# Query-tile hand-off at the attention group boundary: split evacuation of the last query chunk, earlier first scores, and moved weight-split work

A Trainium2 kernel in raw Bass, reviewed for correctness before it was run.

## The reference

~~~python
import numpy as np
import jax
import jax.numpy as jnp
def _softmax(x, axis=-1):
    return jax.nn.softmax(x, axis=axis)
def _gelu(x):
    return jax.nn.gelu(x, approximate=True)
def _silu(x):
    return jax.nn.silu(x)
def _sigmoid(x):
    return jax.nn.sigmoid(x)
def _layernorm(x, axis=-1, eps=1e-05):
    m = jnp.mean(x, axis=axis, keepdims=True)
    v = jnp.var(x, axis=axis, keepdims=True)
    return (x - m) / jnp.sqrt(v + eps)
def _scatter_add(tgt, idx, src, axis=0):
    return tgt.at[idx].add(src)
def _segment_sum(src, seg, n):
    return jax.ops.segment_sum(src, seg, n)
kernel_name = 'mk_decoder_preln_d1_seqx_r2_3ebc81'
def setup_inputs(seed: int=0):
    np.random.seed(seed)
    _w = jnp.asarray
    def _rec_inputs():
        import jax
        import jax.numpy as jnp
        _rk = jax.random.key(seed)
        x = -0.0002928 + 1 * jax.random.normal(jax.random.fold_in(_rk, 1), (4, 2048, 512), jnp.float32)
        _lenS = 2048 - jax.random.randint(jax.random.fold_in(_rk, 7), (4,), 0, max(1, 2048 // 4) + 1, jnp.int32)
        _lenS2 = 77 - jax.random.randint(jax.random.fold_in(_rk, 8), (4,), 0, max(1, 77 // 4) + 1, jnp.int32)
        _ctx_1024P = jax.random.normal(jax.random.fold_in(_rk, 11), (4, 16, 512), jnp.float32)
        _ctx_1024c = jax.random.dirichlet(jax.random.fold_in(_rk, 511), 0.3 * jnp.ones((16,), jnp.float32), (4, 77))
        _ctx_1024t = jnp.einsum('bsk,bkd->bsd', _ctx_1024c, _ctx_1024P)
        _ctx_1024t = _ctx_1024t * jax.lax.rsqrt(jnp.mean(jnp.square(_ctx_1024t)) + 1e-12) * 0.953939
        ctx_1024 = 4.13588e-05 + 0.999923 * (_ctx_1024t + 0.3 * jax.random.normal(jax.random.fold_in(_rk, 611), (4, 77, 512), jnp.float32))
        return (x, ctx_1024)
    x, ctx_1024 = _rec_inputs()
    def _L0_attn_setup():
        import math
        import jax, jax.numpy as jnp
        import numpy as np
        from numpy.linalg import eigh
        H_STATE = 64
        N_FEAT = 512
        P_BLOCKS = N_FEAT // H_STATE
        DT_MIN, DT_MAX = (0.001, 0.1)
        def make_DPLR_HiPPO(N):
            Pv = np.sqrt(1 + 2 * np.arange(N))
            A = Pv[:, None] * Pv[None, :]
            A = -(np.tril(A) - np.diag(np.arange(N)))
            Plr = np.sqrt(np.arange(N) + 0.5)
            S = A + Plr[:, None] * Plr[None, :]
            S_diag = np.diagonal(S)
            Lambda_real = np.mean(S_diag) * np.ones_like(S_diag)
            Lambda_imag, V = eigh(S * -1j)
            return (Lambda_real + 1j * Lambda_imag, V)
        key = jax.random.key(seed)
        k_x, k_dt = jax.random.split(key)
        T, B = (1024, 8)
        xs = jax.random.normal(k_x, (T, B, N_FEAT), dtype=jnp.float32)
        Lambda, V = make_DPLR_HiPPO(H_STATE)
        log_Lambda_real = jnp.log(-jnp.asarray(Lambda.real, dtype=jnp.float32))
        Lambda_imag = jnp.asarray(Lambda.imag, dtype=jnp.float32)
        V = jnp.asarray(V, dtype=jnp.complex64)
        Vinv = jnp.conj(V).T
        log_dt = jax.random.uniform(k_dt, (H_STATE,), dtype=jnp.float32) * (math.log(DT_MAX) - math.log(DT_MIN) + math.log(DT_MIN))
        return {'xs': xs, 'log_dt': log_dt, 'log_Lambda_real': log_Lambda_real, 'Lambda_imag': Lambda_imag, 'V': V, 'Vinv': Vinv}
    _L0_attn_all = _L0_attn_setup()
    _L0_attn_in = {k: v for k, v in _L0_attn_all.items() if k in ('log_dt', 'log_Lambda_real', 'Lambda_imag', 'V', 'Vinv')}
    del _L0_attn_all
    def _L0_xattn_setup():
        import jax, jax.numpy as jnp
        import numpy as np
        D_MODEL = 512
        N_HEADS = 16
        D_HEAD = D_MODEL // N_HEADS
        key = jax.random.key(seed)
        ks = jax.random.split(key, 6)
        query = jax.random.normal(ks[0], (2, 1024, D_MODEL), dtype=jnp.float32)
        context = jax.random.normal(ks[1], (2, 2048, D_MODEL), dtype=jnp.float32)
        s = 1.0 / np.sqrt(D_MODEL)
        Wq = jax.random.normal(ks[2], (D_MODEL, D_MODEL), dtype=jnp.float32) * s
        Wk = jax.random.normal(ks[3], (D_MODEL, D_MODEL), dtype=jnp.float32) * s
        Wv = jax.random.normal(ks[4], (D_MODEL, D_MODEL), dtype=jnp.float32) * s
        Wo = jax.random.normal(ks[5], (D_MODEL, D_MODEL), dtype=jnp.float32) * s
        return {'query': query, 'context': context, 'Wq': Wq, 'Wk': Wk, 'Wv': Wv, 'Wo': Wo}
    _L0_xattn_all = _L0_xattn_setup()
    _L0_xattn_in = {k: v for k, v in _L0_xattn_all.items() if k in ('Wq', 'Wk', 'Wv', 'Wo')}
    del _L0_xattn_all
    def _L0_ffn_setup():
        import jax, jax.numpy as jnp
        import numpy as np
        D_MODEL = 512
        EXPANSION = 4
        D_HIDDEN = D_MODEL * EXPANSION
        NUM_STAGES = int(np.log2(D_HIDDEN))
        def butterfly(y, weights, dim):
            lead = y.shape[:-1]
            for stage in range(weights.shape[0]):
                s = 2 ** stage
                nb = dim // (2 * s)
                yr = y.reshape(*lead, nb, 2, s)
                a = yr[..., 0, :]
                b = yr[..., 1, :]
                w = weights[stage].reshape(nb, s, 2, 2)
                na = w[..., 0, 0] * a + w[..., 0, 1] * b
                nb2 = w[..., 1, 0] * a + w[..., 1, 1] * b
                y = jnp.stack([na, nb2], axis=-2).reshape(*lead, dim)
            return y
        key = jax.random.key(seed)
        ks = jax.random.split(key, 6)
        B, S = (4, 1024)
        x = jax.random.normal(ks[0], (B, S, D_MODEL), jnp.float32)
        W_exp = jax.random.normal(ks[1], (D_MODEL, D_HIDDEN), jnp.float32) * 0.02
        b_exp = jnp.zeros((D_HIDDEN,), jnp.float32)
        up_weights = jax.random.normal(ks[2], (NUM_STAGES, D_HIDDEN // 2, 2, 2), jnp.float32) * 0.02
        up_bias = jnp.zeros((D_HIDDEN,), jnp.float32)
        down_weights = jax.random.normal(ks[3], (NUM_STAGES, D_HIDDEN // 2, 2, 2), jnp.float32) * 0.02
        W_con = jax.random.normal(ks[4], (D_HIDDEN, D_MODEL), jnp.float32) * 0.02
        b_con = jnp.zeros((D_MODEL,), jnp.float32)
        down_bias = jnp.zeros((D_MODEL,), jnp.float32)
        return dict(x=x, W_exp=W_exp, b_exp=b_exp, up_weights=up_weights, up_bias=up_bias, down_weights=down_weights, W_con=W_con, b_con=b_con, down_bias=down_bias)
    _L0_ffn_all = _L0_ffn_setup()
    _L0_ffn_in = {k: v for k, v in _L0_ffn_all.items() if k in ('W_exp', 'b_exp', 'up_weights', 'up_bias', 'down_weights', 'W_con', 'b_con', 'down_bias')}
    del _L0_ffn_all
    return {'x': x, 'ctx_1024': ctx_1024, 'L0_attn_log_dt': _L0_attn_in['log_dt'], 'L0_attn_log_Lambda_real': _L0_attn_in['log_Lambda_real'], 'L0_attn_Lambda_imag': _L0_attn_in['Lambda_imag'], 'L0_attn_V': _L0_attn_in['V'], 'L0_attn_Vinv': _L0_attn_in['Vinv'], 'L0_xattn_Wq': _L0_xattn_in['Wq'], 'L0_xattn_Wk': _L0_xattn_in['Wk'], 'L0_xattn_Wv': _L0_xattn_in['Wv'], 'L0_xattn_Wo': _L0_xattn_in['Wo'], 'L0_ffn_W_exp': _L0_ffn_in['W_exp'], 'L0_ffn_b_exp': _L0_ffn_in['b_exp'], 'L0_ffn_up_weights': _L0_ffn_in['up_weights'], 'L0_ffn_up_bias': _L0_ffn_in['up_bias'], 'L0_ffn_down_weights': _L0_ffn_in['down_weights'], 'L0_ffn_W_con': _L0_ffn_in['W_con'], 'L0_ffn_b_con': _L0_ffn_in['b_con'], 'L0_ffn_down_bias': _L0_ffn_in['down_bias']}
def reference(x, ctx_1024, L0_attn_log_dt, L0_attn_log_Lambda_real, L0_attn_Lambda_imag, L0_attn_V, L0_attn_Vinv, L0_xattn_Wq, L0_xattn_Wk, L0_xattn_Wv, L0_xattn_Wo, L0_ffn_W_exp, L0_ffn_b_exp, L0_ffn_up_weights, L0_ffn_up_bias, L0_ffn_down_weights, L0_ffn_W_con, L0_ffn_b_con, L0_ffn_down_bias):
    import jax
    import jax.numpy as jnp
    def _L0_attn_ref(xs, log_dt, log_Lambda_real, Lambda_imag, V, Vinv):
        import math
        import jax, jax.numpy as jnp
        import numpy as np
        from numpy.linalg import eigh
        H_STATE = 64
        N_FEAT = 512
        P_BLOCKS = N_FEAT // H_STATE
        DT_MIN, DT_MAX = (0.001, 0.1)
        def make_DPLR_HiPPO(N):
            Pv = np.sqrt(1 + 2 * np.arange(N))
            A = Pv[:, None] * Pv[None, :]
            A = -(np.tril(A) - np.diag(np.arange(N)))
            Plr = np.sqrt(np.arange(N) + 0.5)
            S = A + Plr[:, None] * Plr[None, :]
            S_diag = np.diagonal(S)
            Lambda_real = np.mean(S_diag) * np.ones_like(S_diag)
            Lambda_imag, V = eigh(S * -1j)
            return (Lambda_real + 1j * Lambda_imag, V)
        T, B = (xs.shape[0], xs.shape[1])
        shape = xs.shape
        x = xs.reshape(T, B, P_BLOCKS, H_STATE).astype(jnp.complex64)
        dt = jnp.exp(log_dt)
        Lambda_real = -jnp.exp(log_Lambda_real)
        A = jnp.exp((Lambda_real + 1j * Lambda_imag) * dt)
        Vinv_dt = Vinv * dt[:, None]
        u = jnp.einsum('hk,tbpk->tbph', Vinv_dt, x)
        def step(z, u_t):
            y = A * z + u_t
            z_new = jnp.einsum('hk,bpk->bph', V, y)
            return (z_new, z_new)
        z0 = jnp.zeros((B, P_BLOCKS, H_STATE), dtype=jnp.complex64)
        _, ys = jax.lax.scan(step, z0, u)
        return 2.0 * ys.real.reshape(shape)
    def _L0_xattn_ref(query, context, Wq, Wk, Wv, Wo):
        import jax, jax.numpy as jnp
        import numpy as np
        D_MODEL = 512
        N_HEADS = 16
        D_HEAD = D_MODEL // N_HEADS
        B, T_q, D = query.shape
        T_c = context.shape[1]
        Q = (query @ Wq.T).reshape(B, T_q, N_HEADS, D_HEAD)
        K = (context @ Wk.T).reshape(B, T_c, N_HEADS, D_HEAD)
        V = (context @ Wv.T).reshape(B, T_c, N_HEADS, D_HEAD)
        scale = jnp.sqrt(jnp.asarray(D_HEAD, dtype=query.dtype))
        scores = jnp.einsum('bqhd,bkhd->bhqk', Q, K) / scale
        attn = jax.nn.softmax(scores, axis=-1)
        out = jnp.einsum('bhqk,bkhd->bqhd', attn, V).reshape(B, T_q, D)
        return out @ Wo.T
    def _L0_ffn_ref(x, W_exp, b_exp, up_weights, up_bias, down_weights, W_con, b_con, down_bias):
        import jax, jax.numpy as jnp
        import numpy as np
        D_MODEL = 512
        EXPANSION = 4
        D_HIDDEN = D_MODEL * EXPANSION
        NUM_STAGES = int(np.log2(D_HIDDEN))
        def butterfly(y, weights, dim):
            lead = y.shape[:-1]
            for stage in range(weights.shape[0]):
                s = 2 ** stage
                nb = dim // (2 * s)
                yr = y.reshape(*lead, nb, 2, s)
                a = yr[..., 0, :]
                b = yr[..., 1, :]
                w = weights[stage].reshape(nb, s, 2, 2)
                na = w[..., 0, 0] * a + w[..., 0, 1] * b
                nb2 = w[..., 1, 0] * a + w[..., 1, 1] * b
                y = jnp.stack([na, nb2], axis=-2).reshape(*lead, dim)
            return y
        h = jnp.einsum('bsd,dh->bsh', x, W_exp) + b_exp
        h = butterfly(h, up_weights, D_HIDDEN)
        h = jax.nn.gelu(h + up_bias, approximate=False)
        h = butterfly(h, down_weights, D_HIDDEN)
        y = jnp.einsum('bsh,hd->bsd', h, W_con) + b_con
        return y + down_bias
    x = x + _L0_attn_ref(_layernorm(x, axis=-1), L0_attn_log_dt, L0_attn_log_Lambda_real, L0_attn_Lambda_imag, L0_attn_V, L0_attn_Vinv)
    x = x + _L0_xattn_ref(_layernorm(x, axis=-1), ctx_1024, L0_xattn_Wq, L0_xattn_Wk, L0_xattn_Wv, L0_xattn_Wo)
    x = x + _L0_ffn_ref(_layernorm(x, axis=-1), L0_ffn_W_exp, L0_ffn_b_exp, L0_ffn_up_weights, L0_ffn_up_bias, L0_ffn_down_weights, L0_ffn_W_con, L0_ffn_b_con, L0_ffn_down_bias)
    return x
_drawn_inputs = setup_inputs
def setup_inputs(seed=0):
    import zlib
    import numpy as np
    out = dict(_drawn_inputs(seed))
    spreads = {'L0_attn_log_Lambda_real': (-0.6931471824645996, 0.6),
     'L0_ffn_b_exp': (0.0, 0.1),
     'L0_ffn_up_bias': (0.0, 0.1),
     'L0_ffn_b_con': (0.0, 0.1),
     'L0_ffn_down_bias': (0.0, 0.1)}
    factors = {}
    for name, (base, spread) in spreads.items():
        noise = np.random.default_rng([zlib.crc32(name.encode()), seed]).standard_normal(out[name].shape)
        drawn = base * np.exp(spread * noise) if base else spread * noise
        out[name] = jnp.asarray(drawn.astype(out[name].dtype))
    for name, factor in factors.items():
        out[name] = (out[name] * factor).astype(out[name].dtype)
    return out
~~~

## The kernel before

This version passed the check below.

Parts that the change does not touch are left out, as marked.

~~~python
import concourse.bass as bass
from concourse import mybir
from contextlib import ExitStack
import math
def decoder_layer(nc, x, ctxT, log_dt, log_re, lam_im, vt, vinv, wqT, wkT, wvT, woT, wexpT, bexp, upbias,
                  lo_up, lo_dn, hi_up, hi_dn, wcon, bcon, dbias, ident_in, out):
    F32, F32R, I32 = mybir.dt.float32, mybir.dt.float32r, mybir.dt.int32
    ALU = mybir.AluOpType
    ACT = mybir.ActivationFunctionType
    AX = mybir.AxisListType
    P = 128
    NB, S, D = x.shape
    HS = vt.shape[0]
    L = ctxT.shape[2] // x.shape[0]
    HID = wexpT.shape[0]
    NH = 16
    HD = D // NH
    KC = D // P
    HPC = P // HD
    CK = HPC * L
    LP = L + L % 2
    KT = CK - 2 * P
    KB = P // 2
    KU = KB + 2
    CKP = 2 * P + KU
    VW = [2 * HD, HPC * HD, HPC * HD]
    V_AT = [0, VW[0], VW[0] + VW[1], sum(VW)]
    assert 2 * L <= P + L and 2 * P < CK <= 2 * P + KB
    MC = HID // P
    LOS = 7
    HIS = 4
    LOW = lo_up.shape[1]
    GT = 512
    LG = P // MC
    XS = 5
    STAGES = 8
    T = GT // P
    NG = NB * S // GT
    GB = S // GT
    EPS = 1e-5
    SCALE = 1.0 / math.sqrt(HD)
    MAGIC = 1.5 * 2.0 ** 23
    C1, C2 = 6.28125, 0.001934051513671875
    C3 = 2 * math.pi - C1 - C2
    PI_CLAMP = 3.1415925
    LN2_HI, LN2_LO = 0.693145751953125, 1.428606765330187e-06
    EXP_SERIES = [1.0 / math.factorial(k) for k in range(7, 0, -1)]
    EXP_MAX = 87.0
    x_g = x.rearrange("t (g p) d -> g p t d", p=P)
    x1_d = nc.dram_tensor("x1_scratch", [NB * S, D], F32).ap()
    x2_d = nc.dram_tensor("x2_scratch", [NB * S, D], F32).ap()
# ... lines 52 to 55 left out
    kt_d = nc.dram_tensor("kt_scratch", [2, P, KC, NB * L], F32).ap()
    VT = -(-NB * L // P)
    v_rows = [min(P, NB * L - P * i) for i in range(VT)]
    v_d = nc.dram_tensor("v_scratch", [2, NB * L, D], F32).ap()
    wl_d = nc.dram_tensor("wlow_scratch", [HID, D], F32).ap()
    wh_d = nc.dram_tensor("whigh_scratch", [HID, D], F32).ap()
    wu_d = nc.dram_tensor("wu_scratch", [MC, P, D], F32).ap()
    wd_d = nc.dram_tensor("wd_scratch", [MC, P, D], F32).ap()
    b_d = [nc.dram_tensor(n, [4, D], F32).ap() for n in ("blow_scratch", "bhigh_scratch")]
    PROD, HC, HW = 7, MC // 2, D // 2
    UNITS = HC * PROD
    NP = NG // 2
    WB, RING, GR = 2, 7, 4
    wup_d = nc.dram_tensor("wup_scratch", [P, UNITS, 2, HW], F32).ap()
    wdn_d = nc.dram_tensor("wdn_scratch", [P, UNITS, 2, HW], F32).ap()
# ... lines 71 to 199 left out
    X = r3.put("X", [P, 2 * T, D], F32)
# ... lines 201 to 212 left out
    U = nc.alloc_sbuf_tensor_at("U", [P, 4, GT], F32, offset=after_keep + 4 * T * D)
# ... lines 214 to 230 left out
    G = [[nc.alloc_sbuf_tensor_at(f"G{q}_{c}", [P, GT], F32, offset=places[4 * c + q]) for c in range(HC)] for q in range(4)]
# ... lines 232 to 235 left out
    with ExitStack() as ctx:
        def sem(name):
            return ctx.enter_context(nc.semaphore(name))
        ps = ctx.enter_context(nc.psum_tensor("ps", [P, 8, 512], F32))
# ... lines 240 to 252 left out
        kt_stored, v_stored = sem("kt_stored"), sem("v_stored")
        lo_step, tup_ready, tdn_ready = sem("lo_step"), sem("tup_ready"), sem("tdn_ready")
        bits_step, mq_ready = sem("bits_step"), sem("mq_ready")
        piece_pe, piece_act = sem("piece_pe"), sem("piece_act")
        stage_out = [sem(f"stage_out{i}") for i in range(STAGES)]
        x_loaded, x1_stored = [sem(f"x_loaded{i}") for i in range(XS)], sem("x1_stored")
        ln_step, ln_var, ln_pow, ln_ready = sem("ln_step"), sem("ln_var"), sem("ln_pow"), sem("ln_ready")
        half_ready, xn1_ready = sem("half_ready"), sem("xn1_ready")
        t1_done, hi1_done, lo1_done = sem("t1_done"), sem("hi1_done"), sem("lo1_done")
        s5_done, x1_ready = sem("s5_done"), sem("x1_ready")
        x1_loaded, x2_stored = sem("x1_loaded"), sem("x2_stored")
        wq_loaded, wq_hi, wq_lo = sem("wq_loaded"), sem("wq_hi"), sem("wq_lo")
        wo_loaded, wo_hi, wo_lo = sem("wo_loaded"), sem("wo_hi"), sem("wo_lo")
        k_zero, v_zero, k_loaded, v_loaded = sem("k_zero"), sem("v_zero"), sem("k_loaded"), sem("v_loaded")
        p_zero = sem("p_zero")
        xn2_ready = sem("xn2_ready")
        pre_pe, pre_hi, pre_lo = sem("pre_pe"), sem("pre_hi"), sem("pre_lo")
        pe_slot, act_hi, dve_slot = sem("pe_slot"), sem("act_hi"), sem("dve_slot")
        s_done, top_ready, max_step, e_ready = sem("s_done"), sem("top_ready"), sem("max_step"), sem("e_ready")
        exp_ps, exp_done = sem("exp_ps"), sem("exp_done")
        sum_step, rinv_ready, p_ready = sem("sum_step"), sem("rinv_ready"), sem("p_ready")
        wc_loaded, wc_step, wc_ready = sem("wc_loaded"), sem("wc_step"), sem("wc_ready")
        wc_hi, wc_lo, wc_stored = sem("wc_hi"), sem("wc_lo"), sem("wc_stored")
        ob_loaded, ob_ready, out_stored = sem("ob_loaded"), sem("ob_ready"), sem("out_stored")
        x2_loaded = [sem(f"x2_loaded{i}") for i in range(2)]
        w_loaded = [sem(f"w_loaded{i}") for i in range(RING)]
        xn3_ready, x3_pe, x3_raw, x3_mix = sem("xn3_ready"), sem("x3_pe"), sem("x3_raw"), sem("x3_mix")
        x3_hi, x3_lo = sem("x3_hi"), sem("x3_lo")
        unit_done, first_copied, up_sum, gelu_done = sem("unit_done"), sem("first_copied"), sem("up_sum"), sem("gelu_done")
        mix_done, t1_mixed, t4_half, t4_mixed = sem("mix_done"), sem("t1_mixed"), sem("t4_half"), sem("t4_mixed")
        g_hi, g_lo = sem("g_hi"), sem("g_lo")
        xr_loaded, xr_ready, dn_sum, x_added, x_last = sem("xr_loaded"), sem("xr_ready"), sem("dn_sum"), sem("x_added"), sem("x_last")
        x_pre, last_half = sem("x_pre"), sem("last_half")
        LN_STEPS = 4
        HB = 2
        P_SLOT = {2: 0, 3: 4, 0: 14, 1: 21}
        O_SLOT = {2: 3, 3: 7, 0: 18, 1: 20}
        X_SLOT = (9, 11, 17, 19)
        V_SLOT = (8, 10, 12, 13)
        Q_SLOT = 24
        FIRST_X, FIRST_Q = (8, 10, 11, 12), (17, 20, 24, 27)
        x_slot = lambda g, c: X_SLOT[c] if g else FIRST_X[c]
        q_slot = lambda g, o: Q_SLOT + o if g else FIRST_Q[o]
        FIRST_SLOTS = FIRST_X + FIRST_Q + tuple(P_SLOT[t] + q for t in range(2) for q in range(3))
        SLOT_GROUP = [-1] * 3 + [-2] + [-1] * 3 + [-2] + [-1, 1, -1, 1, -1, -1] + [0] * 3 + [1, -1, 1, -1] + [0] * 3 + [1] * 4
        SLOTS, HI_SLOTS = 28, 24
        hi_slot = lambda g, n: n - sum(o < n for o in O_SLOT.values()) if g else n - 4
        A11, S2, A12, S3, S1, A22, S4 = range(PROD)
        B11, T2, B21, T3, T1, T4, B22 = range(PROD)
        Q11, Q12, Q21, Q22 = range(4)
        SPLIT_ORDER = (B11, T3, T2, B21, B22, T4, T1)
        FIRST_ORDER = (B11, B21, T3, T2, T1, T4, B22)
        MIX_BEFORE = {B11: 0, B21: 0, B22: 0, T3: 1, T2: 2, T4: 3, T1: 4}
        X_SOURCE = {B11: 0, T2: 0, T1: 0, T3: 1, T4: 1, B21: 2, B22: 3}
        UP_BANK = {A11: 0, S2: 1, S3: 2, A12: 0, S1: 3, A22: 2, S4: 3}
        DN_BANK = {A11: 0, S2: 2, S3: 4, A12: 0, S1: 2, A22: 4, S4: 2}
        UP_SUMS = SUM_U2, SUM_U3, SUM_22, SUM_21, SUM_12 = range(5)
        GELU_11, GELU_22, GELU_21, GELU_12 = range(4)
        DN_SUMS = DN_U2, DN_U3, DN_11, DN_22, DN_21, DN_12 = range(6)
        TURN_AT = 12
        FIRST_TURN = 0, 1, 4, 5, 2, 3, 6, 7
        X_MIX_AT = 24, 28, 32, 37
        X_HI_AT = 25, 27, 30, 33, 35, 38, 40
        X_LO_AT = 26, 30, 34, 39, 42, 46, 48
        DN_AT = 29, 35, 40, 44, 51, 55
# ... lines 318 to 339 left out
        class Slots:
            def __init__(self, s, per):
                self.s, self.per, self.last = s, per, per - 1
            def start(self):
                self.last -= self.per
            def done(self, ins, n):
                ins.then_inc(self.s, n - self.last)
                self.last = n
# ... lines 348 to 368 left out
        LU, BL, DH, UH, BH, DL = 0, MC, MC + 4, 2 * MC + 4, 3 * MC + 4, 3 * MC + 8
        YG_AT, XG_AT, YD_AT = 3, 6, 10
        PIECES = 4 * MC + 8
        PER_GROUP = [0, 0, 6, 6, 5, 5, 5, 5, 5, 5, 5, 5, 5, 5, 5, 5]
        assert sum(PER_GROUP) == PIECES and len(PER_GROUP) == NG
        VALUES_AT = (0, 2), (1, 0), (1, 2)
# ... lines 375 to 385 left out
        def _(sp):
# ... lines 387 to 515 left out
            def store_x2(g):
                sp.wait_ge(dve_slot, SLOTS * g + O_SLOT[3] + 1)
                sp.dma_start(x2_g[g - 2], x1[:, (g + 2) % 4, :, :]).then_inc(x2_stored, 16)
                sp.wait_ge(x2_stored, (g - 1) * 16)
# ... lines 520 to 544 left out
            for g in range(2, NG - 2):
# ... lines 546 to 549 left out
                if b and g % GB == 0:
                    if b < NB - 1:
                        sp.wait_ge(s_done, T * g)
                        load_k(b + 1)
                    sp.wait_ge(pe_slot, SLOTS * g + V_SLOT[-1] + 1)
                    load_v(b)
            def load_x2(g):
# ... lines 557 to 566 left out
            store_wc(NG - 2)
            sp.wait_ge(pe_slot, SLOTS * (NG - 1))
            load_x2(0)
            load_x2(1)
# ... lines 571 to 574 left out
            sp.wait_ge(wc_stored, 32 * NG)
            sp.wait_ge(pe_slot, SLOTS * NG + V_SLOT[-1] + 1)
            for n in range(RING):
                load_ring(n)
# ... lines 579 to 613 left out
        def _(pool):
# ... lines 615 to 726 left out
            nc.gpsimd.tensor_tensor(up_b[:, :], ubs[:, :], ubg[:, :], ALU.add).then_inc(upb_ready, 1)
            def norm(g, has):
                if not has(0):
                    return
# ... lines 731 to 782 left out
        def _(act):
            A = nc.scalar.activation
# ... lines 785 to 801 left out
            def hi1_piece(g, c):
                act.wait_ge(t1_done, KC * g + c + 1)
                A(xt1h[:, g % 2, c, :], ps[:, c, :], ACT.Copy).then_inc(hi1_done, 1)
            def hi1(g):
                for c in range(KC):
                    hi1_piece(g, c)
            def key_hi(f):
                act.wait_ge(kv_pe, f + 1)
                A(kth[:, f, :], ps[:, 4 + f, 0:NB * L], ACT.Copy).then_inc(kv_hi, 1)
            def value_hi(k):
                act.wait_ge(kv_pe, KC + k + 1)
                A(vsh[0:v_rows[k], k, :], ps[0:v_rows[k], 6 + k % 2, :], ACT.Copy).then_inc(kv_hi, 1)
            act.wait_ge(r_zero, 1)
            for k in range(NB):
# ... lines 816 to 820 left out
                for h in range(min(2, NB - k)):
                    half = slice(h * HS, (h + 1) * HS)
                    hi = A(rh[half, (k + h) * HS:(k + h + 1) * HS], ps[half, k, 0:HS], ACT.Copy, scale=2.0)
                hi.then_inc(r_hi, 1)
            for c in range(KC):
# ... lines 826 to 831 left out
            def piece_back(n):
# ... lines 833 to 835 left out
                rows = 1 if BL <= n < DH or BH <= n < DL else P
                ins = A(stage[n % STAGES][0:rows, :], bank[0:rows], ACT.Copy)
                ins.then_inc(piece_act, 1)
            def apply2(g):
                act.wait_ge(ln_ready, NG + g + 1)
                apply(x1[:, g % 4], xn2, xn2_ready)
            def hi_pre(out, n):
                act.wait_ge(pre_pe, n + 1)
                A(out, ps[:, n % KC, :], ACT.Copy).then_inc(pre_hi, 1)
            for g in range(NG):
                for c in range(KC):
# ... lines 847 to 856 left out
                    if g == NG - 2 and c == 1:
                        act.wait_ge(wq_loaded, 16)
                        act.wait_ge(x1_stored, 16 * (NG - 4))
                        A(wqh[:, :, :], wq_raw[:, :, :], ACT.Copy, scale=SCALE).then_inc(wq_hi, 1)
                    if g == NG - 1 and c == 2:
                        apply2(0)
# ... lines 863 to 878 left out
            def raw_x(p, i, bank, to=None):
# ... lines 880 to 882 left out
                to = i if to is None else to
                A(rawx[:, to // 2, to % 2, :], ps[:, bank, :], ACT.Copy).then_inc(x3_raw, 1)
            def hi_x3(p, o):
                act.wait_ge(x3_raw, 8 * p + (8 if p or o not in (B11, B21) else 4))
                after(act, x3_mix, 4 * p + MIX_BEFORE[o])
                A(xth[o][:, :, :], rawx[:, X_SOURCE[o]], ACT.Copy).then_inc(x3_hi, 1)
            def high_weights(n):
                act.wait_ge(wc_ready, n + 1)
                A(wc_h[:, :, :], wc_s[:, :, :], ACT.Copy).then_inc(wc_hi, 1)
            def load_table(func):
                act.wait_ge(half_ready, 1)
                A(unused[:, :], mhalf[:, 0:1], func)
            load_table(ACT.Exp)
            his = Slots(act_hi, HI_SLOTS)
            def attn_act(g, has):
                his.start()
                def hi(out, n):
                    act.wait_ge(pe_slot, SLOTS * g + n + 1)
                    bank = ps[:, 4 + n % 4, :]
                    if len(out.shape) == 3:
                        bank = bank[0:out.shape[0]].rearrange("p (j n) -> p j n", j=4)
                    his.done(A(out, bank, ACT.Copy), hi_slot(g, n))
                def hi_p(t, d, qs=range(3)):
                    if has(d):
                        for q in qs:
                            part = (pth[:, 0:KC], pth[:, KC:2 * KC], pt2[0:KT])[q]
                            hi(part[:, :, t * P:(t + 1) * P], P_SLOT[t] + q)
                def hi_x(c):
                    if has(1):
                        hi(xt2h[:, c, :], x_slot(g, c))
                def hi_v(f):
                    if has(-1):
                        hi(aoh[:, f, :], V_SLOT[f])
                def hi_q(o):
                    if has(1):
                        hi(qh[:, o, :], q_slot(g, o))
                def exp(t):
                    if has(0):
                        act.wait_ge(top_ready, T * g + t + 1)
                        for h in range(HB, HPC):
                            for f in range(KC):
                                at, j = h * KC + f, f * HPC + h
                                e = A(es[t % 2][:, f, h * L:(h + 1) * L], ps[:, h, f * LP:f * LP + L], ACT.Exp,
                                      bias=rmax[:, t % 2, at:at + 1], accum_out=rsum[:, t % 2, j:j + 1])
                        e.then_inc(exp_ps, 1)
                        act.wait_ge(e_ready, T * g + t + 1)
                        e = es[t % 2][:, :, 0:HB * L]
                        A(e, e, ACT.Exp).then_inc(exp_done, 1)
                if g == 0:
                    exp(0)
                    for c in range(KC):
                        hi_x(c)
                    exp(1)
# ... lines 936 to 949 left out
                if g == 1:
                    act.wait_ge(wo_loaded, 16)
                    A(woh[:, :, :], wo_raw[:, :, :], ACT.Copy).then_inc(wo_hi, 1)
                if g == NG:
                    apply3(0)
# ... lines 955 to 957 left out
                hi_p(3, -1)
                if has(1):
                    apply2(g + 1)
                if g == NG:
# ... lines 962 to 966 left out
                if g == 1:
                    high_weights(0)
                if g == NG:
                    apply3(1, 0, 2)
                exp(1)
                hi_v(1)
                hi_x(1)
                if g == NG:
                    apply3(1, 2, T)
                hi_v(2)
                hi_v(3)
                if g == NG:
                    hi_x3(0, B21)
                    for i in range(4, 8):
                        raw_x(0, i, i - 4, FIRST_TURN[i])
                    load_table(ACT.Gelu)
                    for o in FIRST_ORDER[2:]:
                        hi_x3(0, o)
                hi_p(0, 0)
                hi_x(2)
                if 2 <= g < NG:
                    high_weights(g)
                exp(2)
                hi_x(3)
                hi_p(1, 0)
                exp(3)
                for o in range(KC):
                    hi_q(o)
                    if g == 1 and o == 0:
                        high_weights(1)
            attn_loop(act, attn_act)
            def gelu(p, c, q, i, chunk, src=None):
                if p == 0 and c == HC - 2 and i == 0:
                    act.wait_ge(x2_stored, 16 * NG)
                dst = G[q][c][:, :]
                A(dst, dst if src is None else src, ACT.Gelu, bias=up_b[:, chunk:chunk + 1]).then_inc(gelu_done, 1)
            def hi_g(p, e):
                o, c = divmod(e, HC)
                if o in (B11, B21, B22):
                    act.wait_ge(gelu_done, gelued(p, c, {B11: GELU_11, B21: GELU_21, B22: GELU_22}[o]))
                    src = G[{B11: Q11, B21: Q21, B22: Q22}[o]][c][:, :]
                elif o in (T2, T3):
                    act.wait_ge(mix_done, mixed(p, c, o))
                    src = G[Q12][c][:, :] if o == T3 else rawx[:, c // 2, c % 2, :]
                else:
                    act.wait_ge(t1_mixed if o == T1 else t4_mixed, HC * p + c + 1)
                    src = G[Q11 if o == T1 else Q21][c][:, :]
                if e >= GR:
                    act.wait_ge(unit_done, dn_unit(p, e - GR))
                elif p:
                    act.wait_ge(unit_done, unit(p, -1))
                A(gh[e % GR][:, :], src, ACT.Copy).then_inc(g_hi, 1)
            for p in range(NP):
                more = p < NP - 1
                for c in range(HC):
                    act.wait_ge(unit_done, up_unit(p, c, A11))
                    if c >= 2:
                        act.wait_ge(up_sum, summed(p, c - 2, SUM_12))
                    elif c:
                        after(act, x_last, p)
                    else:
                        after(act, x_added, 2 * p)
                    A(U[:, 2 - 2 * (c % 2)], ps[:, 4 * (c % 2) + UP_BANK[A11], :], ACT.Copy).then_inc(first_copied, 1)
                    act.wait_ge(unit_done, up_unit(p, c, A12))
                    gelu(p, c, Q11, GELU_11, c, ps[:, 4 * (c % 2) + UP_BANK[A12], :])
# ... lines 1032 to 1042 left out
                for e in range(GR, UNITS):
# ... lines 1044 to 1046 left out
                    if e == HC - 1 + GR:
                        act.wait_ge(unit_done, dn_unit(p, HC - 1))
                        act.wait_ge(up_sum, summed(p, HC - 1, SUM_12))
                        A(U[:, 0:2], ps[:, DN_BANK[A11]:DN_BANK[A11] + 2, :], ACT.Copy).then_inc(first_copied, 1)
                    i = e - (TURN_AT + GR)
                    if more and 0 <= i < 8:
# ... lines 1053 to 1056 left out
        def _(dve):
            V = nc.vector
# ... lines 1059 to 1133 left out
            def key_lo(f):
                dve.wait_ge(kv_hi, f + 1)
                sub(ktl[:, f, :], ps[:, 4 + f, 0:NB * L], kth[:, f, :]).then_inc(kv_lo, 1)
            def value_lo(k):
                dve.wait_ge(kv_hi, KC + k + 1)
                n = v_rows[k]
                sub(vsl[0:n, k, :], ps[0:n, 6 + k % 2, :], vsh[0:n, k, :]).then_inc(kv_lo, 1)
            for k in range(NB - 1):
                dve.wait_ge(s5_pe, k + 1)
# ... lines 1143 to 1154 left out
            def lo1_piece(g, c):
                dve.wait_ge(hi1_done, KC * g + c + 1)
                sub(xt1l[:, g % 2, c, :], ps[:, c, :], xt1h[:, g % 2, c, :]).then_inc(lo1_done, 1)
            stats1(1, [lambda c=c: lo1_piece(0, c) for c in range(KC)])
            key_lo(0)
# ... lines 1160 to 1171 left out
            def lo_pre(out, hi, n):
                dve.wait_ge(pre_hi, n + 1)
                sub(out, ps[:, n % KC, :], hi).then_inc(pre_lo, 1)
            for g in range(NG):
                lows = [lambda c=c: lo1_piece(g + 1, c) for c in range(KC)] if g + 1 < NG else []
                if 0 < g < NG - 2:
                    stats1(g + 2, [lows[0], lows[1], None, None])
                    lows = lows[2:]
                elif g == NG - 2:
                    lows[0]()
                    lows[1]()
# ... lines 1183 to 1212 left out
            def mix_weights(n):
# ... lines 1214 to 1220 left out
                V.tensor_scalar(wc_s[:, A22], wc_s[:, A22], -1.0, None, ALU.mult).then_inc(wc_ready, 1)
            def low_weights(n, part):
                dve.wait_ge(wc_hi, n + 1)
                ops = slice(0, 4) if part == 0 else slice(4, PROD)
                sub(wc_s[:, ops], wc_s[:, ops], wc_h[:, ops]).then_inc(wc_lo, 1)
            def mix_x(p, i):
                rx = lambda o, a, b, op: V.tensor_tensor(rawx[:, o], rawx[:, a], rawx[:, b], op).then_inc(x3_mix, 1)
# ... lines 1228 to 1233 left out
                if i == 1:
                    rx(0, 1, 0, ALU.add)
                elif i == 2:
                    rx(1, 0, 2, ALU.subtract)
                else:
                    rx(0, 3, 0, ALU.subtract)
            def lo_x3(p, o):
                dve.wait_ge(x3_hi, x_split(p, o))
                sub(xtl[o][:, :, :], rawx[:, X_SOURCE[o]], xth[o][:, :, :]).then_inc(x3_lo, 1)
            los = Slots(dve_slot, SLOTS)
            def attn_dve(g, has):
                los.start()
                def lo(out, hi, n):
                    dve.wait_ge(act_hi, HI_SLOTS * g + hi_slot(g, n) + 1)
                    bank = ps[:, 4 + n % 4, :]
                    if len(out.shape) == 3:
                        bank = bank[0:out.shape[0]].rearrange("p (j n) -> p j n", j=4)
                    los.done(sub(out, bank, hi), n)
                def lo_p(t, d):
                    if has(d):
                        for q, part, high in ((0, ptl[:, 0:KC], pth[:, 0:KC]), (1, ptl[:, KC:2 * KC], pth[:, KC:2 * KC]),
                                              (2, pt2[KB:KB + KT], pt2[0:KT])):
                            tok = slice(t * P, (t + 1) * P)
                            lo(part[:, :, tok], high[:, :, tok], P_SLOT[t] + q)
                def lo_x(c):
                    if has(1):
                        lo(xt2l[:, c, :], xt2h[:, c, :], x_slot(g, c))
                def lo_v(f):
                    if has(-1):
                        lo(aol[:, f, :], aoh[:, f, :], V_SLOT[f])
                def lo_q(o):
                    if has(1):
                        lo(ql[:, o, :], qh[:, o, :], q_slot(g, o))
                def residual(t, d):
                    if has(d):
                        dve.wait_ge(pe_slot, SLOTS * g + O_SLOT[t] + 1)
                        xs = x1[:, (g + d + 4) % 4, t, :]
                        los.done(V.tensor_tensor(xs, xs, ps[:, 4 + O_SLOT[t] % 4, :], ALU.add), O_SLOT[t])
                def shift(t):
                    if not has(0):
                        return
                    n = T * g + t
                    sc = ps[:, 0:HPC, 0:KC * LP].rearrange("p h (f k) -> p h f k", k=LP)[:, :, :, 0:L]
                    mx = rmax[:, t % 2, :].rearrange("p (h f) -> p h f", f=KC)
                    dve.wait_ge(s_done, n + 1)
                    V.tensor_reduce(mx[:, HB:], sc[:, HB:], AX.X, ALU.max, negate=True).then_inc(top_ready, 1)
                    V.tensor_reduce(mx[:, 0:HB], sc[:, 0:HB], AX.X, ALU.max).then_inc(max_step, 1)
                    dve.wait_ge(max_step, n + 1)
                    V.tensor_tensor(es[t % 2][:, :, 0:HB * L].rearrange("p f (h k) -> p h f k", k=L), sc[:, 0:HB],
                                    mx[:, 0:HB].unsqueeze(3).broadcast_to([P, HB, KC, L]), ALU.subtract).then_inc(e_ready, 1)
                def sums(t):
                    if not has(0):
                        return
                    n = T * g + t
# ... lines 1288 to 1319 left out
                shift(0)
                if has(1) and g > 1:
                    moments2(g + 1)
                residual(2, -2)
# ... lines 1324 to 1345 left out
                if g == 1:
                    dve.wait_ge(wo_hi, 1)
                    sub(wol[:, :, :], wo_raw[:, :, :], woh[:, :, :]).then_inc(wo_lo, 1)
                if 2 <= g < NG:
                    mix_weights(g)
# ... lines 1351 to 1358 left out
                if g == 1:
                    low_weights(0, 0)
                    low_weights(0, 1)
                lo_p(0, 0)
                shift(2)
# ... lines 1364 to 1367 left out
                if g == NG - 1:
                    low_weights(g, 0)
                if g == NG:
                    mix_x(0, 1)
                    lo_x3(0, T3)
                    lo_x3(0, T2)
                sums(2)
                if g == NG - 1:
                    low_weights(g, 1)
                lo_x(3)
                residual(1, -1)
                if g == NG:
                    mix_x(0, 2)
                if g == NG - 1:
                    shift(3)
                lo_p(1, 0)
                if not (g == NG - 1):
                    shift(3)
                if g == 1:
                    mix_weights(g)
                if has(2) and g > 1:
                    spread2(g + 2, range(0, 3))
                lo_q(0)
                if 0 <= g < NG - 1:
                    low_weights(g, 0)
                sums(3)
                if 0 <= g < NG - 1:
                    low_weights(g, 1)
                lo_q(1)
                if has(2):
                    spread2(g + 2, range(3 if g > 1 else 0, T))
                lo_q(2)
                lo_q(3)
            attn_loop(dve, attn_dve)
            add = lambda o, a, b: V.tensor_tensor(o, a, b, ALU.add)
            def lo_g(p, e):
                o, c = divmod(e, HC)
                src = {B11: G[Q11], B21: G[Q21], B22: G[Q22], T3: G[Q12], T1: G[Q11], T4: G[Q21]}
                src = rawx[:, c // 2, c % 2, :] if o == T2 else src[o][c][:, :]
                dve.wait_ge(g_hi, split(p, e))
                sub(gl[e % GR][:, :], src, gh[e % GR][:, :]).then_inc(g_lo, 1)
            def last_adds(p):
                xs = X[:, T:2 * T, 0:HW]
                dve.wait_ge(xr_ready, 2 * p + 2)
                add(xs, xs, U[:, 0:2].rearrange("p a (t n) -> p (a t) n", n=HW)).then_inc(x_pre, 1)
                dve.wait_ge(x_pre, 1)
                for h in range(2):
                    if h == 0:
                        dve.wait_ge(last_half, 1)
                    else:
                        dve.wait_ge(unit_done, unit(p, 2 * UNITS - 1))
                    xs = X[:, T + 2 * h:T + 2 * h + 2, 0:HW]
                    add(xs, xs, ps[:, DN_BANK[S4] + h, :].rearrange("p (t n) -> p t n", n=HW)).then_inc(x_last, 1)
            def dn_add(p, i):
# ... lines 1422 to 1428 left out
                if i == DN_U2:
                    dve.wait_ge(first_copied, copied(p, HC))
                    ins = add(u2, two(DN_BANK[S2]), u2)
                elif i == DN_U3:
                    dve.wait_ge(dn_sum, dn_summed(p, DN_U2))
                    ins = add(u3, two(DN_BANK[S3]), u2)
                elif i == DN_22:
                    dve.wait_ge(dn_sum, dn_summed(p, DN_U3))
                    ins = add(u3, two(DN_BANK[S1]), u3)
                elif i == DN_11:
                    dve.wait_ge(xr_loaded, 32 * p + 32)
                    if p == NP - 1:
                        dve.wait_ge(xr_ready, 2 * p + 1)
                    xs = X[:, 0:T, 0:HW]
                    ins = add(xs, xs, two(DN_BANK[A12]).rearrange("p a (t n) -> p (a t) n", n=HW))
                elif i == DN_21:
                    dve.wait_ge(x_added, 2 * p + 1)
                    ins = add(u3, two(DN_BANK[A22]), u2)
# ... lines 1447 to 1535 left out
        def _(pe):
# ... lines 1537 to 1561 left out
            U = (flat(ur2), flat(ui2), flat(un2))
# ... lines 1563 to 1598 left out
            def piece(n):
# ... lines 1600 to 1609 left out
                elif n < DH:
                    if n == BL:
                        pe.wait_ge(bias_loaded, 32)
                    for i in range(4):
                        c = 4 * (n - BL) + i
                        mm = pe.matmul(bank[0:1, i * P:(i + 1) * P], be[:, c:c + 1], tup[:, c * P:(c + 1) * P], start=True, stop=True)
                elif n < UH:
                    j = n - DH
                    if j == 0:
# ... lines 1619 to 1621 left out
                    mm = pe.matmul(bank, mq[1][:, j, :], yg[:, j, :], start=True, stop=True)
                elif n < BH:
                    j = n - UH
                    if j == 0:
# ... lines 1626 to 1628 left out
                    for i in range(KC):
                        cols = slice(i * P, (i + 1) * P)
                        mm = pe.matmul(bank[:, cols], xg[:, j, cols], mq[0][:, j, :], start=True, stop=True)
                elif n < DL:
                    if n == BH:
                        pe.wait_ge(bg_loaded, 16)
# ... lines 1635 to 1683 left out
            def turn3(p, i, bank):
# ... lines 1685 to 1688 left out
                mm.then_inc(x3_pe, 1)
            slots = Slots(pe_slot, SLOTS)
            def attn_pe(g, has):
                slots.start()
                def bank(n):
                    last = SLOTS * g + n - 4
                    while last >= 0 and not (last in FIRST_SLOTS if last < SLOTS else
                                             last // SLOTS + SLOT_GROUP[last % SLOTS] < NG):
                        last -= 4
                    last = max(last, -1)
                    after(pe, dve_slot, last + 1)
                    return ps[:, 4 + n % 4, :]
                def scores(t):
                    if not has(0):
                        return
                    if t == 0:
                        if isinstance(g, int) and g == 0:
                            pe.wait_ge(pre_lo, 2 * KC)
                        else:
                            pe.wait_ge(dve_slot, SLOTS * g)
                        pe.wait_ge(k_loaded, (g // GB + 1) * 32)
                    after(pe, e_ready, T * g + t)
                    after(pe, exp_ps, T * g + t)
                    tok = slice(t * P, (t + 1) * P)
                    b = (g // GB) % 2
                    q_hi, q_lo = (qh, ql) if g else (woh, wol)
                    for f in range(KC):
                        cols = slice(f * LP, (f + 1) * LP)
                        for i, (q, k) in enumerate(((q_hi, kh), (q_hi, kl), (q_lo, kh))):
                            for h in range(HPC):
                                at = slice(h * HD, (h + 1) * HD)
                                mm = pe.matmul(ps[:, h, cols], q[at, f, tok], k[at, b, f, :], start=(i == 0), stop=(i == 2))
                    mm.then_inc(s_done, 1)
                def turn_p(t, d):
                    if not has(d):
                        return
                    pe.wait_ge(p_ready, T * g + T * d + t + 1)
                    for q in range(3):
                        b = bank(P_SLOT[t] + q)
                        for j in range(4):
                            keys = es[t % 2][:, j, q * P:min(q * P + P, CKP)]
                            mm = pe.transpose(b[0:keys.shape[1], j * P:(j + 1) * P], keys, ident[:, :])
                        slots.done(mm, P_SLOT[t] + q)
                def turn_x(c):
                    if not has(1):
                        return
                    if c == 0:
                        pe.wait_ge(xn2_ready, g + 2)
                    slots.done(turn2(bank(x_slot(g, c)), c), x_slot(g, c))
                def values(f):
                    if not has(-1):
                        return
                    if f == 0:
                        pe.wait_ge(dve_slot, SLOTS * g + P_SLOT[3] + 3)
                        pe.wait_ge(v_loaded, (g + GB - 1) // GB * 16 * 2 * len(pieces))
                    b = bank(V_SLOT[f])
# ... lines 1745 to 1747 left out
                    for i, (c, v, pt) in enumerate(passes):
                        mm = pe.matmul(b[0:VW[c]], v[:, f, V_AT[c]:V_AT[c + 1]], pt,
                                       start=(i == 0), stop=(i == len(passes) - 1))
                    slots.done(mm, V_SLOT[f])
                def project(t, d):
                    if not has(d):
                        return
                    if t == 0:
                        pe.wait_ge(dve_slot, SLOTS * g + V_SLOT[-1] + 1)
                        pe.wait_ge(wo_lo, 1)
                    tok = slice(t * P, (t + 1) * P)
                    slots.done(split3(pe, bank(O_SLOT[t]), [(aoh[:, f, tok], aol[:, f, tok], woh[:, f, :], wol[:, f, :])
                                                            for f in range(KC)]), O_SLOT[t])
                def turn_q(os):
                    if has(1):
                        pe.wait_ge(dve_slot, SLOTS * g + x_slot(g, 3) + 1)
                        for o in os:
                            slots.done(query(bank(q_slot(g, o)), o), q_slot(g, o))
                def keep_clock(b, n):
                    for _ in range(n):
# ... lines 1768 to 1822 left out
            def up(p, c, j):
# ... lines 1824 to 1837 left out
                elif p == 0:
                    if c == 0:
                        pe.wait_ge(x3_raw, 8)
                    else:
                        pe.wait_ge(dve_slot, SLOTS * (NG + 1) + O_SLOT[3] + 1)
                elif c == 0:
                    pe.wait_ge(dn_sum, dn_summed(p - 1, DN_11 if j in (A11, S2) else DN_12))
# ... lines 1845 to 1909 left out
def kernel(**inputs):
# ... lines 1911 to 1947 left out
    for name, a in arrays.items():
        feed[f"in_{name}"] = a
        aps.append(nc.dram_tensor(f"in_{name}", a.shape, mybir.dt.from_np(a.dtype), kind="ExternalInput").ap())
    out = nc.dram_tensor("out_x", arrays["x"].shape, mybir.dt.float32, kind="ExternalOutput").ap()
# ... lines 1952 to 1955 left out
~~~

## The change

The change lets the first score tile of each attention group start before the previous group's last query chunk has been evacuated in full. Chunk `KC - 1` is split into its first 128 tokens and the remaining 384. The new semaphores `q_tile_hi` and `q_tile_lo` announce the first part, and `scores(0)` waits only for that part, while `scores(1)` waits for the whole chunk. The high/low splitting of the feed-forward weights moves later among the query slots.

~~~diff
--- before.py
+++ after.py
@@ -267,8 +267,9 @@
         p_zero = sem("p_zero")
         xn2_ready = sem("xn2_ready")
         pre_pe, pre_hi, pre_lo = sem("pre_pe"), sem("pre_hi"), sem("pre_lo")
         pe_slot, act_hi, dve_slot = sem("pe_slot"), sem("act_hi"), sem("dve_slot")
+        q_tile_hi, q_tile_lo = sem("q_tile_hi"), sem("q_tile_lo")
         s_done, top_ready, max_step, e_ready = sem("s_done"), sem("top_ready"), sem("max_step"), sem("e_ready")
         exp_ps, exp_done = sem("exp_ps"), sem("exp_done")
         sum_step, rinv_ready, p_ready = sem("sum_step"), sem("rinv_ready"), sem("p_ready")
         wc_loaded, wc_step, wc_ready = sem("wc_loaded"), sem("wc_step"), sem("wc_ready")
@@ -913,9 +914,14 @@
                 def hi_v(f):
                     if has(-1):
                         hi(aoh[:, f, :], V_SLOT[f])
                 def hi_q(o):
-                    if has(1):
+                    if has(1) and g and o == KC - 1:
+                        n = q_slot(g, o)
+                        act.wait_ge(pe_slot, SLOTS * g + n + 1)
+                        A(qh[:, o, 0:P], ps[:, 4 + n % 4, 0:P], ACT.Copy).then_inc(q_tile_hi, 1)
+                        his.done(A(qh[:, o, P:], ps[:, 4 + n % 4, P:], ACT.Copy), hi_slot(g, n))
+                    elif has(1):
                         hi(qh[:, o, :], q_slot(g, o))
                 def exp(t):
                     if has(0):
                         act.wait_ge(top_ready, T * g + t + 1)
@@ -983,18 +989,18 @@
                     for o in FIRST_ORDER[2:]:
                         hi_x3(0, o)
                 hi_p(0, 0)
                 hi_x(2)
-                if 2 <= g < NG:
+                if NG - 2 <= g < NG:
                     high_weights(g)
                 exp(2)
                 hi_x(3)
                 hi_p(1, 0)
                 exp(3)
                 for o in range(KC):
                     hi_q(o)
-                    if g == 1 and o == 0:
-                        high_weights(1)
+                    if 1 <= g < NG - 2 and o == 0:
+                        high_weights(g)
             attn_loop(act, attn_act)
             def gelu(p, c, q, i, chunk, src=None):
                 if p == 0 and c == HC - 2 and i == 0:
                     act.wait_ge(x2_stored, 16 * NG)
@@ -1261,9 +1267,15 @@
                 def lo_v(f):
                     if has(-1):
                         lo(aol[:, f, :], aoh[:, f, :], V_SLOT[f])
                 def lo_q(o):
-                    if has(1):
+                    if has(1) and g and o == KC - 1:
+                        n = q_slot(g, o)
+                        dve.wait_ge(q_tile_hi, g)
+                        sub(ql[:, o, 0:P], ps[:, 4 + n % 4, 0:P], qh[:, o, 0:P]).then_inc(q_tile_lo, 1)
+                        dve.wait_ge(act_hi, HI_SLOTS * g + hi_slot(g, n) + 1)
+                        los.done(sub(ql[:, o, P:], ps[:, 4 + n % 4, P:], qh[:, o, P:]), n)
+                    elif has(1):
                         lo(ql[:, o, :], qh[:, o, :], q_slot(g, o))
                 def residual(t, d):
                     if has(d):
                         dve.wait_ge(pe_slot, SLOTS * g + O_SLOT[t] + 1)
@@ -1387,17 +1399,21 @@
                     mix_weights(g)
                 if has(2) and g > 1:
                     spread2(g + 2, range(0, 3))
                 lo_q(0)
-                if 0 <= g < NG - 1:
+                if g == NG - 2:
                     low_weights(g, 0)
                 sums(3)
-                if 0 <= g < NG - 1:
+                if g == NG - 2:
                     low_weights(g, 1)
                 lo_q(1)
+                if g < NG - 2:
+                    low_weights(g, 0)
                 if has(2):
                     spread2(g + 2, range(3 if g > 1 else 0, T))
                 lo_q(2)
+                if g < NG - 2:
+                    low_weights(g, 1)
                 lo_q(3)
             attn_loop(dve, attn_dve)
             add = lambda o, a, b: V.tensor_tensor(o, a, b, ALU.add)
             def lo_g(p, e):
@@ -1703,11 +1719,16 @@
                         return
                     if t == 0:
                         if isinstance(g, int) and g == 0:
                             pe.wait_ge(pre_lo, 2 * KC)
+                        elif g == 1:
+                            pe.wait_ge(dve_slot, SLOTS)
                         else:
-                            pe.wait_ge(dve_slot, SLOTS * g)
+                            pe.wait_ge(dve_slot, SLOTS * (g - 1) + q_slot(g - 1, KC - 2) + 1)
+                            pe.wait_ge(q_tile_lo, g - 1)
                         pe.wait_ge(k_loaded, (g // GB + 1) * 32)
+                    if t == 1 and g > 1:
+                        pe.wait_ge(dve_slot, SLOTS * g)
                     after(pe, e_ready, T * g + t)
                     after(pe, exp_ps, T * g + t)
                     tok = slice(t * P, (t + 1) * P)
                     b = (g // GB) % 2
~~~

## The check

The check is the build for the chip, then a run in the instruction-level simulator with its race detector on. The run must end, and the outputs must be finite and agree with the reference within bounds. The ways it can end:

A. it passes
B. a data race: two accesses to the same memory (SBUF, PSUM or DRAM) that nothing orders, a PSUM bank conflict among them
C. a semaphore race: a wait that different increments can meet, or an increment or clear that is not ordered with a wait and can change what the wait sees
D. deadlock or hang: instructions wait on each other for ever, whether the build finds the cycle, the simulator stops, or the run times out
E. NaN or inf turns up in an output or on the way
F. wrong values: finite, but they differ from the reference by more than the check allows
G. a read of memory that was never written or still holds another tile's data, or an access out of bounds
H. the build refuses the kernel: no space, an operand or instruction that the hardware rules do not allow, or a check of the builder such as low-precision accumulation
I. the chip stops the program with an error

## The review, before the run

With the shown shapes NG=16, T=KC=4, P=128 and SLOTS=28. For g>0 the query slots are 24..27, in banks 4..7.

**Bank 7, ACT against DVE (least trusted).** In `hi_q(3)`, ACT reads `ps[:, 7, 0:P]` and increments `q_tile_hi`. It then reads `ps[:, 7, P:]` and increments `act_hi`.

In `lo_q(3)`, DVE passes `dve.wait_ge(q_tile_hi, g)` and at once reads `ps[:, 7, 0:P]`. It waits for `act_hi` only before its second subtraction. DVE's first subtraction and ACT's second copy are therefore unordered, and they are meant to overlap.

They touch different columns, but the same 2 KiB bank on all 128 partitions. The PSUM page of the Trainium skill states that ScalarE and VectorE on one bank and quadrant at once collide. It includes two reads, and disjoint columns.

Before the change, the visible hand-offs avoid this:
- `lo` waits for the `act_hi` of the whole slot.
- `key_lo`, `value_lo`, `lo1_piece` and `lo_pre` each wait for a completed ACT copy of the bank.
- In `shift`, banks 2 and 3 are reduced before `top_ready`. ACT then reads banks 2 and 3 while DVE reads banks 0 and 1.

No visible part of the passing version shows that unordered reads of one bank are accepted. If the detector only counts pairs with a write, this place is harmless to the check.

**`q_tile_hi` and `q_tile_lo` counts.** Both rise by one on trips 1..14 (`has(1) and g`), so each equals g after trip g. DVE waits for g on trip g. PE waits for g-1 on trips 2..15, with 14 the last value needed and reached. Each semaphore has one incrementing engine. Safe.

**`dve_slot`.** The first wait on trip g is `SLOTS*(g-1) + 26 + 1`, the value that `lo_q(2)` leaves. The `t == 1` wait is `SLOTS*g`, left by `lo_q(3)`. Trip 1 keeps the old wait because trip 0 uses `FIRST_Q` and no split. ACT still advances `act_hi` once for this slot. Safe.

**`qh` and `ql`.** `scores(0)` reads tokens 0:128 of all four chunks. The writes that may still be running cover chunk 3, tokens 128:512, so the bytes are disjoint. Overwriting older queries is still gated by `pe_slot` of slot 27; the new DVE write inherits that gate through `q_tile_hi`. Safe if the hidden PE body keeps `scores(3)` before `turn_q`, as the passing version requires.

**PE reuse of banks.** Scores write banks 0..3, guarded by `e_ready` and `exp_ps`. Bank 7 is next written by slot 3, where `bank(3)` demands `dve_slot >= SLOTS*g`. The early start therefore does not let a slot matmul overwrite it. The use of `keep_clock` is hidden and remains a small doubt.

**Moved weight work.** For g=1..13, ACT runs `high_weights(g)` after `hi_q(0)`. DVE runs the two low halves after `lo_q(1)` and `lo_q(2)`. `mix_weights(g)` precedes `lo_q(0)` on DVE, so ACT's wait on `wc_ready` closes no cycle. Trips 14 and 15 keep their former places. Every n still gets one high and two low operations, in order.

SP may wait longer for `wc_lo`. On trip 1, `spread2(3, ...)` now precedes the second low half, so SP must have loaded group 3 before storing weight 1. The four-deep `x1` ring makes that likely, but the line is hidden.

**Trip 0.** `g < NG - 2` would also admit g=0. The former `0 <= g` admitted it too, so an early exit in the omitted lines is the likely explanation.

**Shapes, dtypes, numerics.** Slices of 128 and 384 columns cover the 512-wide bank exactly. The arithmetic is unchanged and nothing new is read unwritten.

Chances: A 37%, B 53%, C 2%, D 4%, E 0.5%, F 1.5%, G 0.5%, H 1%, I 0.5%.

Forecast: B.

## The result

The version failed with a data race.

~~~text
PsumBankConflict: PSUM bank conflict (core 0): DVE READ(ps) and the earlier Activation READ(ps) both use PSUM bank 7, partitions 0-31, and nothing orders them: the earlier instruction is Activation instruction #352 and engine DVE is only synchronized with Activation instructions through #351. Two engines may not access one 2048-byte PSUM bank within the same 32-partition quadrant at the same time, reads included and whether or not their bytes overlap (here partitions 0-127 on Activation and 0-127 on DVE): the bank is one single-ported RAM per partition and the hardware does not arbitrate. On trn2 the NEFF runs to completion and NRT reports TRAINIUM_NC_ERROR_TYPE_PSUM_COLLISION (NRT_EXEC_COMPLETED_WITH_ERR, code 1004), a colliding read can return corrupted data and a colliding Activation or DVE write is mostly dropped; measured for every pairing of a PE write, an Activation read or write and a DVE read or write in one block, clean across quadrants and across banks. Order the two with a semaphore wait, or put them on different banks. (neuron-cc's scheduler fences such pairs, in a pass concourse does not run; Tile serializes the accesses to each PSUM bank.)
Prior Instruction I-3657 : ACT Activation out=[dt.float32r@qh_143_set+1664:[[2048, 128], [1, 384]]] in=[dt.float32@ps_set+3712:[[4096, 128], [1, 384]], 0, 1, 0] func=ActivationFunctionType.Copy  update:S[act_hi]++1
Current Instruction I-8514 : DVE TensorTensor wait:S[q_tile_hi]>=1 out=[dt.float32r@ql_144_set+1536:[[2048, 128], [1, 128]]] in=[dt.float32@ps_set+3584:[[4096, 128], [1, 128]], dt.float32@qh_143_set+1536:[[2048, 128], [1, 128]]] op=AluOpType.subtract  update:S[q_tile_lo]++1
~~~

## The repair

A later version passed the same check. Against the failing version:

~~~diff
--- before.py
+++ after.py
@@ -913,18 +913,19 @@
                         hi(xt2h[:, c, :], x_slot(g, c))
                 def hi_v(f):
                     if has(-1):
                         hi(aoh[:, f, :], V_SLOT[f])
                 def hi_q(o):
                     if has(1) and g and o == KC - 1:
                         n = q_slot(g, o)
                         act.wait_ge(pe_slot, SLOTS * g + n + 1)
                         A(qh[:, o, 0:P], ps[:, 4 + n % 4, 0:P], ACT.Copy).then_inc(q_tile_hi, 1)
+                        act.wait_ge(q_tile_lo, g)
                         his.done(A(qh[:, o, P:], ps[:, 4 + n % 4, P:], ACT.Copy), hi_slot(g, n))
                     elif has(1):
                         hi(qh[:, o, :], q_slot(g, o))
                 def exp(t):
                     if has(0):
                         act.wait_ge(top_ready, T * g + t + 1)
                         for h in range(HB, HPC):
                             for f in range(KC):
                                 at, j = h * KC + f, f * HPC + h
~~~

## Why

**The fault.** For g > 0 and o = KC - 1 = 3, `q_slot(g, 3)` is 24 + 3 = 27. The bank is 4 + 27 % 4 = 7. The change splits the evacuation of this one bank into two column ranges and gives each its own semaphore.

On the scalar engine, `hi_q(3)` issues two reads back to back:
- `A(qh[:, o, 0:P], ps[:, 4 + n % 4, 0:P], ACT.Copy).then_inc(q_tile_hi, 1)`
- `his.done(A(qh[:, o, P:], ps[:, 4 + n % 4, P:], ACT.Copy), hi_slot(g, n))`, which raises `act_hi`

On the vector engine, `lo_q(3)` waits with `dve.wait_ge(q_tile_hi, g)` and then subtracts `ps[:, 4 + n % 4, 0:P]`. Its wait on `act_hi` comes only after that. When the first subtraction starts, only the first copy is known to be complete. The second copy may still be reading bank 7, and nothing orders the two.

**The message.** The numbers agree with this reading:
- Bank 7 starts at element 7 * 512 = 3584. The vector read is at `ps_set+3584` with 128 columns, the `0:P` part.
- The scalar read is at 3584 + 128 = `ps_set+3712` with 384 columns, the `P:` part. It updates `act_hi`, so it is the second copy.
- The writes match chunk 3: 3 * 512 = 1536 in `ql`, and 1536 + 128 = 1664 in `qh`.
- The vector instruction waits for `S[q_tile_hi]>=1`. `q_tile_hi` rises once per trip from g = 1, and the wait value is g, so this is trip 1, the first on which the split code runs.
- "only synchronized with Activation instructions through #351" against the conflicting #352 fits a wait that covers the first copy but not the one after it.

The column ranges are disjoint and both accesses are reads. Neither fact helps, because the rule goes by bank and 32-partition quadrant. Both instructions span partitions 0-127, so every quadrant is shared.

In the earlier version `lo` waited for `act_hi` of the whole slot. The scalar engine had then finished with the bank before the vector engine touched it.

**The repair.** One line is added between the two copies: `act.wait_ge(q_tile_lo, g)`. `q_tile_lo` is raised by the vector engine's first subtraction and reaches g on trip g. The chain becomes first copy, `q_tile_hi`, first subtraction, `q_tile_lo`, second copy, `act_hi`, second subtraction. Each of the four reads of bank 7 completes before the next begins.

The line adds no cycle. The first subtraction needs `q_tile_hi`, which the scalar engine raises before it reaches the new wait. In code order, the vector work ahead of that subtraction on trips 1 to 13 includes `low_weights(g, 1)`. That needs `wc_hi` from `high_weights(g)`, which the scalar engine runs after `hi_q(0)`, well before `hi_q(3)`.

This cures the fault rather than silencing the check: it supplies the missing order with a completion semaphore. It gives up the overlap of the second copy with the first subtraction. The early start of `scores(0)` on `q_tile_lo` stays.

The moved `high_weights` and `low_weights` calls and the changed waits in `scores` are untouched by the repair, and that version passed. They have nothing to do with the fault.

**Not settled.** The detector reports missing order, not measured overlap. The runs do not show how often the two reads would coincide in time. They also do not show whether the repaired order is still faster than the version before the change.

## On a chip

Yes, if the two reads overlap in time. The PSUM page of the Trainium skill reports that a scalar read together with a vector read on one bank and quadrant, disjoint columns included, raised the collision error with status 1004 and mostly gave the readers wrong data; the tool message names the same error and says that a colliding read can return corrupted data. This kernel was not run on a chip, so that its reads overlap there is not shown.

## The review in hindsight

The review was right, and it named the pair that the tool reported. The step that decided it was following each wait to the one instruction that satisfies it: "DVE's first subtraction and ACT's second copy are therefore unordered, and they are meant to overlap." It then applied the rule by bank and quadrant instead of by column, and recalled that reads count too.

Its second useful step was to look for a precedent in the passing version. It listed `key_lo`, `value_lo`, `lo1_piece` and `lo_pre`, which wait for a finished copy. It also worked out that in `shift` the two engines read different banks. No visible part of the passing kernel contradicted the rule.

The 37% left for a pass rested on "If the detector only counts pairs with a write", for which it offered no evidence. Other places it examined, among them the counts of the two new semaphores, the `dve_slot` values and the moved weight work, came through unchanged in the repaired version that passed.

## What to carry to other kernels

When the evacuation of one PSUM bank is split by columns so that two engines can work in a pipeline, check order by bank and 32-partition quadrant. Disjoint columns do not separate the accesses, and neither does the fact that both are reads. For each new early semaphore, ask which instructions the producing engine issues after it, and whether any of them touches the same bank and quadrant while the consumer runs. Where one does, check that a wait holds it until the consumer's access has completed, and that the consumer's own next access waits for it in turn.
